# A change to a kernel

A Trainium2 kernel in raw Bass. Each change is traced through the code before it is run; then its result is given, and at the end why.

## The inputs

From the reference program:

~~~python
kernel_name = 'mk_xattn_seq_d2_seqx_r8_9f6288'
~~~

The reference program's inputs, by name, type and shape:

~~~text
x: float32 [8, 128, 256]
ctx_2048: float32 [8, 128, 256]
mask_Bx1xSxS2_ff0: float32 [8, 1, 128, 128]
mask_BxS2_ik0: int32 [8, 128]
L0_xattn_Wq: float32 [256, 256]
L0_xattn_bq: float32 [256]
L0_xattn_Wk: float32 [256, 64]
L0_xattn_bk: float32 [64]
L0_xattn_Wv: float32 [256, 64]
L0_xattn_bv: float32 [64]
L0_xattn_Wo: float32 [256, 256]
L0_xattn_bo: float32 [256]
L0_xattn_gamma: float32 [256]
L0_xattn_beta: float32 [256]
L1_xattn_q_w: float32 [256, 256]
L1_xattn_q_b: float32 [256]
L1_xattn_kv_w: float32 [256, 512]
L1_xattn_kv_b: float32 [512]
L1_xattn_out_w: float32 [256, 256]
L1_xattn_out_b: float32 [256]
L1_xattn_postnorm_w: float32 [256]
L1_xattn_mlp_w1: float32 [256, 1024]
L1_xattn_mlp_b1: float32 [1024]
L1_xattn_mlp_w2: float32 [1024, 256]
L1_xattn_mlp_b2: float32 [256]
~~~

## The kernel

This version passes the check below. Parts that the changes do not touch are left out, as marked.

~~~python
from contextlib import ExitStack
import concourse.bass as bass
from concourse import mybir
F32 = mybir.dt.float32
BF16 = mybir.dt.bfloat16
I32 = mybir.dt.int32
ALU = mybir.AluOpType
ACT = mybir.ActivationFunctionType
AX = mybir.AxisListType
NB, S, H = 8, 128, 256
T = NB * S
HC = H // 128
NH0, KV0, D0 = 32, 8, 8
G0 = NH0 // KV0
NH1, D1 = 16, 16
F = 4 * H
FC = F // 128
BIAS_VALUES = HC + 1 + HC + HC + FC
BV_VALUES = KV0 * D0 + H
ROW_VALUES = BV_VALUES + 6 * H
SCALE0 = float(D0) ** -0.5
SCALE1 = 1.0 / D1
EPS = 1e-6
BANKS = 8
LOWEST = -3.0e38
MASKED = -1.0e30
UNITS = 2 * NB
MASK_ROW, MAX_ROW, ROWS = 96, 97, 100
HALF_COL1 = (8 * S, 0)
PAIRS = ((0, 0, 3), (3, 1, 2), (5, 2, 1))
JOB = [(kind, m, b, n) for b, n in ((0, 1), (1, 3), (4, 4)) for kind, m in (("q0", 0), ("q0", 1), ("k0", 0))]
JOB += [("k1", m, b, 4) for b in (0, 4) for m in range(2)]
JOBS0 = len(JOB)
JOBS_L0 = 9
JOB_BUFS = 3
PV_SLOTS, TURN_SLOTS = ((0, 2), (0, 3)), ((1, 3), (1, 5))
LEAD = 1
HIDDEN_AT = {(16, 0): (0,), (16, 2): (1,), (16, 3): (2,), (16, 6): (3,), (16, 7): (4,), (17, 0): (5, 6), (17, 7): (7,)}
QUERY_BLOCKS, KEY_BLOCKS = (0, 1, 2, 0, 1, 0), (2, 1, 0, 1, 0, 0)
BLOCKS = len(KEY_BLOCKS)
QUERY_RUNS, KEY_RUNS = ((0, 3, 0), (3, 2, 0), (5, 1, 0)), ((0, 3, 0), (3, 2, 1), (5, 1, 2))
def cross_attention_layers(nc, xT, x, cT, mask, key_mask, biases, rows, wq0, wk0, wv, wo0, wq1, wk1, wo1, w1, w2, out):
    ctx = ExitStack()
    with ctx:
        def sb(name, shape, dt=F32):
            return ctx.enter_context(nc.sbuf_tensor(name, shape, dt))
        def bank(name):
            return ctx.enter_context(nc.psum_tensor(name, [128, 512], F32))
        def sem(name):
            return ctx.enter_context(nc.semaphore(name))
        q0_parts = nc.dram_tensor("q0_parts", [NB, 3, H, S], BF16, kind="Internal").ap()
        k0_parts = nc.dram_tensor("k0_parts", [NB, 3, KV0 * D0, S], BF16, kind="Internal").ap()
        q1_parts = nc.dram_tensor("q1_parts", [NB, BLOCKS, H, S], BF16, kind="Internal").ap()
        k1_parts = nc.dram_tensor("k1_parts", [2, NB, BLOCKS, H, S], BF16, kind="Internal").ap()
        key_bias_dram = nc.dram_tensor("key_bias_dram", [NB, S], BF16, kind="Internal").ap()
# ... lines 56 to 59 left out
        c_cols = probs[:, 1, HC * T:2 * HC * T].rearrange("p (c t) -> p c t", c=HC)
        wq0_sb, wo0_sb = sb("wq0_sb", [128, HC, H]), sb("wo0_sb", [128, HC, H])
        wk0_sb = sb("wk0_sb", [128, HC, KV0 * D0])
        wv_sb = sb("wv_sb", [128, HC, KV0 * D0 + H])
# ... lines 64 to 94 left out
        attn_cols = sb("attn_cols", [128, HC, S])
        y, y_scaled = sb("y", [128, H]), sb("y_scaled", [128, H])
        stats, mean_var = sb("stats", [128, 6]), sb("mean_var", [128, 2])
        mean_sq, spread, inv_std = sb("mean_sq", [128, 1]), sb("spread", [128, 1]), sb("inv_std", [128, 1])
        normed = sb("normed", [128, 2, H])
        latent_cols = sb("latent_cols", [128, HC, S])
        resid1 = sb("resid1", [128, NB, H])
        resid2 = sb("resid2", [128, NB, H])
        normed_cols = sb("normed_cols", [128, HC, T])
        result = sb("result", [128, 2, H])
        s1_bank = [bank("s1_bank0"), bank("s1_bank1")]
        s2_bank = [bank("s2_bank0"), bank("s2_bank1")]
        pv_bank, ot_bank = bank("pv_bank"), bank("ot_bank")
        m0_bank, m1_bank = bank("m0_bank"), bank("m1_bank")
        h_bank, o_bank = s1_bank + s2_bank, [m0_bank, m1_bank, pv_bank, ot_bank]
        job_bank = [ot_bank, s2_bank[0], s2_bank[1], pv_bank]
        ld_wq0, ld_wk0, ld_wk1, ld_wv = (sem(n) for n in ("ld_wq0", "ld_wk0", "ld_wk1", "ld_wv"))
        ld_x = {0: sem("ld_x0"), 1: sem("ld_x1"), 4: sem("ld_x4")}
        ld_c = {0: sem("ld_c0"), 1: sem("ld_c1"), 4: sem("ld_c4")}
        ld_bias, ld_bv, ld_rows, ld_wo0, ld_w1l, ld_mlp, ld_keym = (sem(n) for n in (
            "ld_bias", "ld_bv", "ld_rows", "ld_wo0", "ld_w1l", "ld_mlp", "ld_keym"))
        consts, bias_scaled, stacks_init, zeroed = sem("consts"), sem("bias_scaled"), sem("stacks_init"), sem("zeroed")
        key_bias_ready, key_bias_stored = sem("key_bias_ready"), sem("key_bias_stored")
        job_mm, job_staged, job_rest, job_mid, job_split = (sem(n) for n in (
            "job_mm", "job_staged", "job_rest", "job_mid", "job_split"))
        job_stored = [sem(f"job_stored{n}") for n in range(JOB_BUFS)]
        vctx_mm, vctx_sb, vlat_mm, vlat_sb, v_ready = (sem(n) for n in (
            "vctx_mm", "vctx_sb", "vlat_mm", "vlat_sb", "v_ready"))
        stack_ld = [[sem(f"stack_ld{par}{half}") for half in range(2)] for par in range(2)]
        ld_mask, ld_resid, mask_ready, mask_rows_ready = (sem(n) for n in (
            "ld_mask", "ld_resid", "mask_ready", "mask_rows_ready"))
# ... lines 126 to 140 left out
        def iterate(eng, step):
            for i in (-1, 0, 1):
                step(i, i % 2, layers(i))
            with eng.Fori(0, 2) as pair:
                step(pair * 2 + 2, 0, layers(2))
                step(pair * 2 + 3, 1, layers(3))
            for i in (6, 7, 8, 9):
                step(i, i % 2, layers(i))
            with eng.Fori(0, 2) as pair:
                step(pair * 2 + 10, 0, layers(10))
                step(pair * 2 + 11, 1, layers(11))
            for i in (14, 15, 16, 17):
                step(i, i % 2, layers(i))
        def layers(i):
            return [(u // NB if 0 <= u < UNITS else None) for u in (i + 1, i, i - 1, i - 2, i + 2)]
        def need(eng, semaphore, count):
            if not isinstance(count, int) or count > 0:
                eng.wait_ge(semaphore, count)
        def alone(eng):
            eng.sem_inc(passed, 1)
        stored_jobs = [stored_before(JOBS0 + (n - JOBS0) % JOB_BUFS) for n in range(JOB_BUFS)]
        def job_views(j):
            kind, m, b, n = JOB[j]
            rows = KV0 * D0 if kind == "k0" else 128
            whole = [t[0:rows, j % JOB_BUFS, 0:n * S].rearrange("c (b t) -> c b t", b=n) for t in (staged, rest)]
            part = part_store[0:rows, j % JOB_BUFS, 0:n * 3 * S].rearrange("c (b p t) -> c b p t", b=n, p=3)
            return whole[0], whole[1], [part[:, :, p, :] for p in range(3)]
        def at(u, size=1):
            return bass.ds(u, size)
        def stack_need(eng, u, par, layer, half):
            if layer == 0:
                n = (u - par) * (16 * 6 // 2) + 16 * 6
            else:
                n = (u - par - NB) * (16 * 3 // 2) + (16 * 6 * NB // 2 + 16 * 3)
            need(eng, stack_ld[par][half], n)
        block = ctx.enter_context(nc.Block())
        @block.sync
        def _(sp):
            def load_columns(b, n):
                cols = slice(b * S, (b + n) * S)
                sp.dma_start(x_cols[:, :, cols], xT[:, :, cols]).then_inc(ld_x[b], 16)
                if b == 0:
                    sp.dma_start(wq0_sb[:, :, :], wq0).then_inc(ld_wq0, 16)
                sp.dma_start(c_cols[:, :, cols], cT[:, :, cols]).then_inc(ld_c[b], 16)
# ... lines 185 to 190 left out
            sp.dma_start(wk1_sb[:, :, :], wk1).then_inc(ld_wk1, 16)
            sp.dma_start(bv_row, rows[:, 0:BV_VALUES].broadcast_to([128, BV_VALUES])).then_inc(ld_bv, 16)
            def store_job(j):
                kind, m, b, n = JOB[j]
                rows = KV0 * D0 if kind == "k0" else 128
                sp.wait_ge(job_split, j + 1)
                if kind == "k1":
                    for block, p in enumerate(KEY_BLOCKS):
                        sp.dma_start(k1_parts[0, b:b + n, block, m * 128:(m + 1) * 128, :].rearrange("b c t -> c b t"),
                                     job_views(j)[2][p]).then_inc(job_stored[j % JOB_BUFS], 16)
                    return
                dst = q0_parts if kind == "q0" else k0_parts
                sp.dma_start(dst[b:b + n, :, m * 128:m * 128 + rows, :].rearrange("b p c t -> c (b p) t"),
                             part_store[0:rows, j % JOB_BUFS, 0:n * 3 * S].rearrange("c (x t) -> c x t", t=S)).then_inc(job_stored[j % JOB_BUFS], 16)
            def store_latents(b):
                for n in range(2):
                    dst = q1_parts[at(b), :, :, :] if n == 0 else k1_parts[1, at(b), :, :, :]
                    sp.wait_ge(job_split, b * 2 + (JOBS0 + 1 + n))
                    alone(sp)
                    for first, count, place in (QUERY_RUNS, KEY_RUNS)[n]:
                        sp.dma_start(dst[:, first:first + count, :, :].rearrange("o p (m c) t -> c (o p m) t", c=128),
                                     parts_lat[:, n, place:place + count, :].rearrange("c p (m t) -> c (p m) t", m=HC)).then_inc(job_stored[n + 1], 16)
            def load_stack(v, par, layer, half):
                need(sp, s2_ready, (v - 2) * BANKS + 4 * (half + 1))
                alone(sp)
                if layer == 0:
                    done = (1 if v == 0 else 2 if v < 4 else 3) if isinstance(v, int) else 3
                    for n in range(JOB_BUFS):
                        sp.wait_ge(job_stored[n], 16 * done)
                    alone(sp)
                    qn, kn = 16 * S, 4 * S
                    for first, part, n in PAIRS:
                        src = q0_parts[at(v), part:part + 1, :, :].rearrange("o c (d h) t -> (o c) d (h t)", d=D0)
                        sp.dma_start(q_stack[first * D0:(first + n) * D0, par, half * qn:(half + 1) * qn],
                                     src[:, :, half * qn:(half + 1) * qn].broadcast_to([n, D0, qn])).then_inc(stack_ld[par][half], 16)
                        src = k0_parts[at(v), 0:n, :, :].rearrange("o c (d h) t -> (o c) d (h t)", d=D0)
                        sp.dma_start(k_stack[first * D0:(first + n) * D0, par, half * kn:(half + 1) * kn],
                                     src[:, :, half * kn:(half + 1) * kn]).then_inc(stack_ld[par][half], 16)
                else:
                    b = v - NB
# ... lines 231 to 238 left out
                    k_halves = k_stack[:, par, :].rearrange("r (c x) -> r c x", c=2)
                    src = q1_parts[at(b), :, :, :].rearrange("o p (d h) t -> (o p d) (h t)", d=D1)
                    sp.dma_start(q_stack[0:BLOCKS * D1, par, cols], src[:, half * n8:(half + 1) * n8]).then_inc(stack_ld[par][half], 16)
                    src = k1_parts[:, at(b), :, :, :].rearrange("a o p (d h) t -> (o p d) a (h t)", d=D1)
                    sp.dma_start(k_halves[0:BLOCKS * D1, :, cols], src[:, :, half * n8:(half + 1) * n8]).then_inc(stack_ld[par][half], 16)
                    sp.wait_ge(key_bias_stored, 16)
                    sp.dma_start(k_stack[MASK_ROW:MASK_ROW + 1, par, cols],
                                 key_bias_dram[at(b), :].rearrange("o (a s) -> o a s", a=1).broadcast_to([1, 8, S])).then_inc(stack_ld[par][half], 16)
            for j in range(3):
                store_job(j)
            sp.wait_ge(stacks_init, 1)
            load_stack(0, 0, 0, 0)
            sp.dma_start(mask_all[:, :, :], mask.rearrange("b q s -> q b s")).then_inc(ld_mask, 16)
            for j in range(3, 5):
                store_job(j)
            load_stack(0, 0, 0, 1)
            store_job(5)
            sp.dma_start(key_mask_sb[:, :], key_mask).then_inc(ld_keym, 16)
            sp.wait_ge(stacks_init, 2)
            for half in range(2):
                load_stack(1, 1, 0, half)
            for j in range(6, JOBS_L0 - 1):
                store_job(j)
            def step(i, par, lay):
                l1, l2, lpv, lpr, lld = lay
                if lld is not None and not i_is(i, -1):
                    load_stack(i + 2, par, lld, 0)
                if l1 is not None:
                    if i_is(i, -1):
                        sp.wait_ge(query_row_set, 2)
                    sp.wait_ge(max_cols_sb, i + 2)
                    heads = NH1 if l1 else NH0
                    sp.dma_start(q_stack[MAX_ROW:MAX_ROW + 3, 1 - par, 0:heads * S],
                                 max_cols[0:3 * heads, :]).then_inc(max_rows, 16)
                if lld is not None and not i_is(i, -1):
                    load_stack(i + 2, par, lld, 1)
                if lpr == 0:
                    store_latents(i - 2)
                if i_is(i, UNITS - 2):
                    sp.dma_start(w1_sb[:, :, :], w1).then_inc(ld_mlp, 16)
                    sp.dma_start(w2_sb[:, :, :], w2).then_inc(ld_mlp, 16)
                if i_is(i, 1):
                    for j in range(JOBS_L0 + 2, JOBS0):
                        store_job(j)
                if i_is(i, -1):
                    store_job(JOBS_L0 - 1)
                    sp.dma_start(resid0[:, :, :], x.rearrange("b q c -> q b c")).then_inc(ld_resid, 16)
                    sp.dma_start(rows_sb[:, BV_VALUES:], rows[:, BV_VALUES:].broadcast_to([128, ROW_VALUES - BV_VALUES])).then_inc(ld_rows, 16)
                    store_job(JOBS_L0)
                    sp.wait_ge(key_bias_ready, 1)
                    sp.dma_start(key_bias_dram, key_bias[:, :]).then_inc(key_bias_stored, 16)
                    sp.dma_start(wq1_sb[:, :, :], wq1).then_inc(ld_w1l, 16)
                    sp.dma_start(wo1_sb[:, :, :], wo1).then_inc(ld_w1l, 16)
                if i_is(i, 0):
                    sp.dma_start(wo0_sb[:, :, :], wo0).then_inc(ld_wo0, 16)
                    store_job(JOBS_L0 + 1)
            iterate(sp, step)
            for b in range(NB):
                sp.wait_ge(result_ready, b + 1)
                sp.dma_start(out[b], result[:, b % 2, :]).then_inc(stored[b % 2], 16)
            for par in range(2):
                sp.wait_ge(stored[par], 16 * NB // 2)
        @block.gpsimd
        def _(pool):
            pool.sem_inc(resid12_ready, 3)
            pool.memset(ident[:, :], 0.0).then_inc(zeroed, 1)
            pool.wait_ge(zeroed, 1)
            pool.affine_select(out=ident[:, :], in_=ident[:, :], compare_op=ALU.not_equal, fill=1.0,
                               base=0, pattern=[[-1, 128]], channel_multiplier=1).then_inc(consts, 1)
            pool.wait_ge(consts, 1)
            pool.tensor_copy(ident_bf[:, :], ident[:, :]).then_inc(consts, 1)
# ... lines 310 to 314 left out
            pool.memset(v1_ones[:, :, :, :, :], 1.0).then_inc(consts, 1)
            def split(j):
                staged_b, rest_b, part = job_views(j)
                pool.wait_ge(job_staged, j + 1)
                pool.wait_ge(job_split, j)
                pool.tensor_tensor(rest_b, staged_b, part[0], ALU.subtract).then_inc(job_rest, 1)
                pool.wait_ge(job_rest, j + 1)
                pool.tensor_copy(part[1], rest_b).then_inc(job_mid, 1)
                pool.wait_ge(job_mid, j + 1)
                pool.tensor_tensor(part[2], rest_b, part[1], ALU.subtract).then_inc(job_split, 1)
            pool.wait_ge(ld_mask, 16)
            pool.tensor_copy(mask_rows[:, 0, :], mask_all[:, 0, :]).then_inc(mask_rows_ready, 1)
            pool.wait_ge(consts, 5)
            def step(i, par, lay):
# ... lines 329 to 333 left out
                if l1 == 0:
# ... lines 335 to 337 left out
                    pool.tensor_copy(mask_sb[:, 1 - par, :], mask_all[:, at(i + 1), :].rearrange("q o s -> q (o s)")).then_inc(mask_ready, 1)
                if i_is(i, -1):
                    for j in range(JOBS_L0, JOBS_L0 + 2):
                        split(j)
                if l2 is not None:
                    need(pool, pv_ready, (i - 1) * 2)
                    alone(pool)
                    if l2 == 0:
                        pool.wait_ge(vctx_sb, NB)
                        pool.tensor_copy(v0_ones[:, par, :, 0:D0],
                                         v_ctx[:, at(i), 0:KV0 * D0].rearrange("p o (k d) -> p (o k) d", d=D0)).then_inc(v_ready, 1)
                    else:
                        pool.tensor_copy(v1_ones[:, par, 0, :, 0:D1],
                                         v_ctx[:, at(i - NB), KV0 * D0:].rearrange("p o (k d) -> p (o k) d", d=D1))
                        pool.wait_ge(vlat_sb, i - NB + 1)
                        alone(pool)
                        pool.tensor_copy(v1_ones[:, par, 1, :, 0:D1],
                                         v_lat[:, at(i - NB), :].rearrange("p o (k d) -> p (o k) d", d=D1)).then_inc(v_ready, 1)
                if i_is(i, 0):
                    pool.wait_ge(ld_resid, 16)
                    pool.wait_ge(ld_rows, 16)
                    for b in range(NB):
                        pool.tensor_tensor(resid0[:, b, :], resid0[:, b, :], bo0_row, ALU.add).then_inc(resid0_ready, 1)
                if i_is(i, 0) or i_is(i, 1):
                    split(JOBS0 - 2 + i)
                if lpr == 0:
                    pool.wait_ge(normed_ready, i - 1)
                    for resid, row in ((resid1, bo1_row), (resid2, b2_row)):
                        pool.tensor_tensor(resid[:, at(i - 2), :].rearrange("p o c -> p (o c)"), normed[:, par, :],
                                           row, ALU.add).then_inc(resid12_ready, 1)
                    for n in range(2):
                        j = (i - 2) * 2 + JOBS0 + n
                        pool.wait_ge(job_rest, j + 1)
                        alone(pool)
                        pool.tensor_copy(lat_part[n][1], rest_lat[:, n, :]).then_inc(job_mid, 1)
                        pool.wait_ge(job_mid, j + 1)
                        pool.tensor_tensor(lat_part[n][2], rest_lat[:, n, :], lat_part[n][1], ALU.subtract).then_inc(job_split, 1)
                if lpv is not None:
                    pool.wait_ge(moments, i)
                    alone(pool)
                    if lpv == 0:
                        pool.tensor_scalar(spread[:, :], mean_var[:, 1:2], EPS, None, ALU.add).then_inc(spread_ready, 1)
                    else:
                        pool.tensor_scalar(spread[:, :], mean_sq[:, :], 1.0 / H, EPS, ALU.mult, ALU.add).then_inc(spread_ready, 1)
                    pool.wait_ge(spread_ready, i)
                    pool.tensor_tensor(inv_std[:, :], spread[:, :], minus_half[:, :], ALU.pow).then_inc(std_ready, 1)
            iterate(pool, step)
        @block.tensor
        def _(pe):
            def project(out_ap, w, cols, m, n):
                for c in range(HC):
                    mm = pe.matmul(out_ap, w[:, c, m * 128:m * 128 + n], cols(c), start=(c == 0), stop=(c == HC - 1))
                return mm
            def job(j):
                kind, m, b, n = JOB[j]
                pe.wait_ge({"q0": ld_wq0, "k0": ld_wk0, "k1": ld_wk1}[kind], 16)
                pe.wait_ge((ld_x if kind == "q0" else ld_c)[b], 16)
                need(pe, job_staged, j - 3)
                w = {"q0": wq0_sb, "k0": wk0_sb, "k1": wk1_sb}[kind]
                src = x_cols if kind == "q0" else c_cols
                rows = KV0 * D0 if kind == "k0" else 128
                project(job_bank[j % 4][0:rows, 0:n * S], w, lambda c: src[:, c, b * S:(b + n) * S], m, rows).then_inc(job_mm, 1)
            def ctx_values(b):
                if b == 0:
                    pe.wait_ge(ld_wv, 16)
                need(pe, vctx_sb, b - 1)
                for c in range(HC):
                    mm = pe.matmul((m0_bank, m1_bank)[b % 2][:, 0:KV0 * D0 + H], c_cols[:, c, b * S:(b + 1) * S], wv_sb[:, c, :],
                                   start=(c == 0), stop=(c == HC - 1))
                mm.then_inc(vctx_mm, 1)
            def pass1(u, par, layer, k):
                if k % 4 == 0:
                    stack_need(pe, u, par, layer, k // 4)
                need(pe, max_ready, u * BANKS + (k - 1))
                dst = s1_bank[k % 2]
                if layer == 0:
                    for g in range(G0):
# ... lines 415 to 424 left out
            def maxima_turned(u, layer, lpr):
                heads = NH1 if layer else NH0
                pe.wait_ge(max_split, u + 1)
                if isinstance(u, int) and u == 0:
                    pe.wait_ge(consts, 2)
                    pe.wait_ge(vctx_sb, NB - 1)
                if lpr == 0:
                    pe.wait_ge(job_staged, (u - 3) * 2 + JOBS0 + 2)
                elif lpr == 1:
                    pe.wait_ge(xT_sb, u - 2)
# ... lines 435 to 437 left out
            def pass2(u, par, layer, k):
                if k == 0:
                    pe.wait_ge(max_rows, u * 16 + 16)
                    if isinstance(u, int) and u == 0:
                        pe.wait_ge(job_staged, JOBS0 - 2)
                need(pe, p_ready, u * BANKS + (k - 1))
                dst = s2_bank[k % 2]
                if layer == 0:
                    if k == 0:
# ... lines 447 to 449 left out
                                  start=(g == 0), stop=False)
                    mm = pe.matmul(dst[:, :], k_stack[0:ROWS, par, k * S:(k + 1) * S],
                                   q_stack[0:ROWS, par, k * 512:(k + 1) * 512], start=False, stop=True)
                else:
                    hg, c = k // 2, k % 2
                    for g in range(4):
                        col = col1(4 * hg + g)
                        mm = pe.matmul(dst[:, g * S:(g + 1) * S], k_stack[0:ROWS, par, c * NH1 * S + col:c * NH1 * S + col + S],
                                       q_stack[0:ROWS, par, col:col + S], start=True, stop=True)
                mm.then_inc(s2_ready, 1)
            def values(u, par, layer, half):
                pe.wait_ge(p_ready, u * BANKS + 4 * (half + 1))
                if half == 0:
                    pe.wait_ge(v_ready, u + 1)
                    if isinstance(u, int) and u == 0:
                        pe.wait_ge(job_staged, JOBS0)
                need(pe, o_sb, u * 2 + half)
                if layer == 0:
                    for j in range(4):
                        kv = 4 * half + j
                        mm = pe.matmul(pv_bank[32 * j:32 * j + 32, :], v0_ones[:, par, kv, :], probs[:, par, kv * 512:(kv + 1) * 512],
                                       start=True, stop=True)
                else:
                    for e in range(2):
                        hg = 2 * half + e
                        for c in range(2):
                            for j in range(4):
                                mm = pe.matmul(pv_bank[32 * j:32 * j + 32, e * S:(e + 1) * S], v1_ones[:, par, c, 4 * hg + j, :],
                                               probs[:, par, (2 * hg + c) * 512 + j * S:(2 * hg + c) * 512 + (j + 1) * S],
                                               start=(c == 0), stop=(c == 1))
                mm.then_inc(pv_ready, 1)
            def values_turned(u, layer, half):
                pe.wait_ge(o_sb, u * 2 + half + 1)
                need(pe, attn_ready, u * 2 + half)
                for g in range(2 if layer else 4):
                    mm = pe.transpose(ot_bank[:, g * S:(g + 1) * S], o_cols[:, half, g * S:(g + 1) * S], ident[:, :])
                mm.then_inc(oT_ready, 1)
            def attention_turned(u, more_max):
                pe.wait_ge(attn_ready, u * 2 + 2)
                if more_max:
                    pe.wait_ge(max_cols_sb, u + 3)
                else:
                    need(pe, xT_sb, u)
                for m in range(HC):
                    mm = pe.transpose(m0_bank[:, m * S:(m + 1) * S], attn[:, m * 128:(m + 1) * 128], ident[:, :])
                mm.then_inc(attnT_ready, 1)
            def out_projection(u, layer, lpr):
                pe.wait_ge(attnT_sb, u + 1)
                pe.wait_ge(ld_w1l if layer else ld_wo0, 32 if layer else 16)
                if lpr == 0:
                    pe.wait_ge(vlat_sb, u)
                elif lpr == 1:
                    pe.wait_ge(y_ready, u)
                w = wo1_sb if layer else wo0_sb
                for c in range(HC):
                    mm = pe.matmul(m1_bank[:, 0:H], attn_cols[:, c, :], w[:, c, :], start=(c == 0), stop=(c == HC - 1))
                mm.then_inc(wo_ready, 1)
            def result_turned(u, par):
                pe.wait_ge(normed_ready, u + 1)
                pe.wait_ge(attnT_sb, u + 1)
                for m in range(HC):
                    mm = pe.transpose(m0_bank[:, m * S:(m + 1) * S], normed[:, par, m * 128:(m + 1) * 128], ident[:, :])
                mm.then_inc(xT_ready, 1)
            def latent_queries(b):
                pe.wait_ge(xT_sb, b + 1)
                pe.wait_ge(ld_w1l, 32)
                need(pe, y_ready, b + 1)
                for m in range(HC):
                    mm = project(m1_bank[:, m * S:(m + 1) * S], wq1_sb, lambda c: latent_cols[:, c, :], m, 128)
                mm.then_inc(job_mm, 1)
            def latent_keys(b):
                for m in range(HC):
                    mm = project(m0_bank[:, m * S:(m + 1) * S], wk1_sb, lambda c: latent_cols[:, c, :], m, 128)
                mm.then_inc(job_mm, 1)
            def latent_values(b):
                pe.wait_ge(job_staged, b * 2 + JOBS0 + 1)
                for c in range(HC):
                    mm = pe.matmul(m1_bank[:, 0:H], latent_cols[:, c, :], wv_sb[:, c, KV0 * D0:], start=(c == 0), stop=(c == HC - 1))
                mm.then_inc(vlat_mm, 1)
            def hidden(n):
                half, m = n // FC, n % FC
                if n == 0:
                    pe.wait_ge(ld_mlp, 32)
                    pe.wait_ge(max_ready, UNITS * BANKS)
                    pe.wait_ge(p_ready, UNITS * BANKS)
                if m == 0:
                    pe.wait_ge(xT_sb, NB + (half + 1) * NB // 2)
                need(pe, h_ready, n - 3)
                project(h_bank[n % 4][:, :], w1_sb, lambda c: normed_cols[:, c, half * 512:(half + 1) * 512], m, 128).then_inc(h_mm, 1)
            def mlp_out(b):
                if b == 0:
# ... lines 541 to 554 left out
            pe.sem_inc(vlat_mm, 1)
            for j in range(JOBS_L0):
                job(j)
            def step(i, par, lay):
# ... lines 559 to 561 left out
                for k in range(BANKS):
# ... lines 563 to 569 left out
                    if k == 3 and lpr == 0:
                        latent_queries(i - 2)
                    if i_is(i, -1):
                        pass1(0, 0, 0, k)
                        if k == 7:
                            maxima_turned(0, 0, None)
                        ctx_values(k)
                        if k % 2:
                            job(JOBS_L0 + k // 2)
                    elif l1 is not None and banks[k]:
                        pass1(i + 1, 1 - par, l1, banks[k][0])
                    if lpv is not None:
                        if k in PV_SLOTS[lpv]:
                            values(i - 1, 1 - par, lpv, PV_SLOTS[lpv].index(k))
                        if k in TURN_SLOTS[lpv]:
                            values_turned(i - 1, lpv, TURN_SLOTS[lpv].index(k))
                    if not i_is(i, -1) and l1 is not None:
                        for n in banks[k][1:]:
                            pass1(i + 1, 1 - par, l1, n)
                    if k == 3 and lpr == 0:
                        latent_keys(i - 2)
                    if k == 4 and lpr == 0:
                        latent_values(i - 2)
                    if k == 5 and not i_is(i, -1) and l1 is not None:
                        maxima_turned(i + 1, l1, lpr)
                    if k == 6 and lpv is not None:
                        attention_turned(i - 1, l1 is not None)
                    if k == 7 and lpv is not None:
                        out_projection(i - 1, lpv, lpr)
                    for n in HIDDEN_AT.get((i, k), ()) if isinstance(i, int) else ():
                        hidden(n)
            iterate(pe, step)
            for n in range(FC, 2 * FC):
                hidden(n)
            for b in range(NB):
                mlp_out(b)
        @block.scalar
        def _(act):
            def stage(j):
                kind, m, b, n = JOB[j]
                rows = KV0 * D0 if kind == "k0" else 128
                if j == 0:
                    act.wait_ge(bias_scaled, 1)
                    act.wait_ge(ld_bias, 16)
                act.wait_ge(job_mm, j + 1)
                need(act, job_split, j - 2)
                need(act, job_stored[j % JOB_BUFS], stored_before(j))
                bias = {"q0": bq0_sb[:, m:m + 1], "k0": bk0_sb[0:rows], "k1": bk1_sb[:, m:m + 1]}[kind]
                scale = SCALE0 if kind == "q0" else 1.0
                src = job_bank[j % 4][0:rows, 0:n * S].rearrange("c (b t) -> c b t", b=n)
                staged_b, _, part = job_views(j)
                act.activation(staged_b, src, ACT.Identity, bias=bias, scale=scale)
                act.activation(part[0], src, ACT.Identity, bias=bias, scale=scale).then_inc(job_staged, 1)
            def stage_latents(b, n):
                j = b * 2 + (JOBS0 + n)
                act.wait_ge(job_mm, j + 1)
                act.wait_ge(job_split, j - 1)
                act.wait_ge(job_stored[n + 1], b * 48 + stored_jobs[n + 1])
                bias, scale = (bq1_sb, SCALE1) if n == 0 else (bk1_sb, 1.0)
                src = (m1_bank, m0_bank)[n]
                for m in range(HC):
                    act.activation(staged_lat[:, n, m * S:(m + 1) * S], src[:, m * S:(m + 1) * S], ACT.Identity,
                                   bias=bias[:, m:m + 1], scale=scale)
                    last = act.activation(lat_part[n][0][:, m * S:(m + 1) * S], src[:, m * S:(m + 1) * S], ACT.Identity,
                                          bias=bias[:, m:m + 1], scale=scale)
                last.then_inc(job_staged, 1)
            def maxima_out(u, layer):
                n = 3 * (NH1 if layer else NH0)
                act.wait_ge(maxT_ready, u + 1)
                need(act, max_rows, u * 16)
                act.copy(max_cols[0:n, :], m0_bank[0:n, 0:S]).then_inc(max_cols_sb, 1)
            def exponentials(u, par, k):
                act.wait_ge(s2_ready, u * BANKS + (k + 1))
                if k % 4 == 0:
                    need(act, pv_ready, (u - 2) * 2 + k // 4 + 1)
                act.activation(probs[:, par, k * 512:(k + 1) * 512], s2_bank[k % 2][:, :], ACT.Exp).then_inc(p_ready, 1)
            def values_out(u, layer, half):
                n = 256 if layer else 512
                act.wait_ge(pv_ready, u * 2 + half + 1)
                need(act, oT_ready, u * 2 + (half - 1))
                act.copy(o_cols[:, half, 0:n], pv_bank[:, 0:n]).then_inc(o_sb, 1)
            def attention_out(u):
                act.wait_ge(attnT_ready, u + 1)
                need(act, wo_ready, u)
                act.copy(attn_cols[:, :, :], m0_bank[:, 0:H].rearrange("p (m t) -> p m t", m=HC)).then_inc(attnT_sb, 1)
            def result_out(u, layer):
                act.wait_ge(xT_ready, u + 3)
                src = m0_bank[:, 0:H].rearrange("p (m t) -> p m t", m=HC)
                if layer == 0:
                    need(act, vlat_mm, u + 1)
                    act.copy(latent_cols[:, :, :], src).then_inc(xT_sb, 1)
                else:
                    act.copy(normed_cols[:, :, bass.ds((u - NB) * S, S)], src).then_inc(xT_sb, 1)
            def query_rows(par):
                act.activation(q_stack[96:128, par, :], ident[96:128, 0:1].broadcast_to([32, NH0 * S]), ACT.Identity,
                               scale=0.0, bias=1.0).then_inc(query_row_set, 1)
            act.wait_ge(consts, 1)
            query_rows(0)
            for j in range(3):
                stage(j)
            query_rows(1)
            for j in range(3, 6):
                stage(j)
            def gelu(n):
                act.wait_ge(h_mm, n + 1)
                if n % FC == 0:
                    act.wait_ge(pv_ready, 2 * UNITS - (2 if n == 0 else 0))
                half, m = n // FC, n % FC
                act.activation(probs[:, half, m * 512:(m + 1) * 512], h_bank[n % 4][:, :], ACT.Gelu_apprx_tanh,
                               bias=b1_sb[:, m:m + 1]).then_inc(h_ready, 1)
            def constant_rows(par):
                n0, n1 = KV0 * S, 2 * NH1 * S
                some = ident[96:128, 0:1]
                act.activation(k_stack[96:128, par, n0:n1], some.broadcast_to([32, n1 - n0]), ACT.Identity,
                               scale=0.0, bias=1.0).then_inc(rows_one, 1)
                act.wait_ge(rows_one, par + 1)
                act.activation(k_stack[MASK_ROW:MASK_ROW + 1, par, n0:n1], some[0:1].broadcast_to([1, n1 - n0]), ACT.Identity,
                               scale=0.0, bias=0.0).then_inc(rows_set, 1)
            def step(i, par, lay):
                l1, l2, lpv, lpr, lld = lay
                for k in range(BANKS):
                    if l2 is not None:
                        exponentials(i, par, k)
                    if i_is(i, -1) and k in (0, 4):
                        constant_rows(k // 4)
                    elif i_is(i, -1) and k < 5:
                        stage(5 + k)
                    if i_is(i, 0) and k in (2, 7):
                        stage(JOBS0 - (2 if k == 2 else 1))
                    if k == 2 and lpr is not None:
                        result_out(i - 2, lpr)
                    if lpv is not None and k in PV_SLOTS[lpv]:
                        values_out(i - 1, lpv, PV_SLOTS[lpv].index(k))
                    if k == 3 and lpr == 0:
                        stage_latents(i - 2, 0)
                    if k == 4 and lpr == 0:
                        stage_latents(i - 2, 1)
                    if k == (7 if i_is(i, -1) else 5) and l1 is not None:
                        maxima_out(i + 1, l1)
                    if i_is(i, -1) and k == 7:
                        stage(JOBS_L0)
                        stage(JOBS_L0 + 1)
                    if k == 6 and lpv is not None:
                        attention_out(i - 1)
                    for n in HIDDEN_AT.get((i, k), ()) if isinstance(i, int) else ():
                        gelu(n)
            iterate(act, step)
# ... lines 717 to 719 left out
        def _(dve):
            def init_stacks(par):
                n = KV0 * S
                dve.memset(k_stack[0:96, par, 0:n].bitcast(F32), 0.0)
                dve.memset(k_stack[96:128, par, 0:n], 1.0).then_inc(stacks_ones, 1)
                dve.memset(q_stack[0:96, par, :].bitcast(F32), 0.0)
                dve.wait_ge(stacks_ones, par + 1)
                dve.memset(k_stack[MASK_ROW:MASK_ROW + 1, par, 0:n].bitcast(F32), 0.0).then_inc(stacks_init, 1)
            def split(j):
                staged_b, rest_b, part = job_views(j)
                dve.wait_ge(job_staged, j + 1)
                dve.tensor_tensor(rest_b, staged_b, part[0], ALU.subtract).then_inc(job_rest, 1)
                dve.wait_ge(job_rest, j + 1)
                dve.tensor_copy(part[1], rest_b).then_inc(job_mid, 1)
                dve.wait_ge(job_mid, j + 1)
                dve.tensor_tensor(part[2], rest_b, part[1], ALU.subtract).then_inc(job_split, 1)
            def latent_rest(b, n):
                j = b * 2 + (JOBS0 + n)
                dve.wait_ge(job_staged, j + 1)
                dve.wait_ge(job_split, j - 1)
                dve.tensor_tensor(rest_lat[:, n, :], staged_lat[:, n, :], lat_part[n][0], ALU.subtract).then_inc(job_rest, 1)
            def context_values(b):
                dve.wait_ge(vctx_mm, b + 1)
                if b == 0:
                    dve.wait_ge(ld_bv, 16)
                n = KV0 * D0 + H
                dve.tensor_tensor(v_ctx[:, b, :], (m0_bank, m1_bank)[b % 2][:, 0:n], bv_row, ALU.add).then_inc(vctx_sb, 1)
            def maxima(u, par, layer, k):
                dve.wait_ge(s1_ready, u * BANKS + (k + 1))
                if k == 0:
                    need(dve, max_split, u)
                    if layer == 0:
                        dve.wait_ge(mask_rows_ready, u + 1)
                if layer == 0:
                    alone(dve)
# ... lines 755 to 763 left out
            def normalise(u, layer, half):
# ... lines 765 to 767 left out
                if layer == 0:
                    turned = ot_bank[:, :].rearrange("q (g j e) -> q j g e", g=G0, j=4)
                    dst = attn[:, half * 128:(half + 1) * 128].rearrange("q (j g d) -> q j g d", j=4, g=G0)
                    d, n = D0, 16
                    inv = inv_sum[:, half, 0:16].rearrange("q (j g a) -> q j g a", j=4, g=G0)
                    shape = [128, 4, G0, D0]
                else:
                    turned = ot_bank[:, 0:2 * S].rearrange("q (e j c) -> q e j c", e=2, j=4)
                    dst = attn[:, half * 128:(half + 1) * 128].rearrange("q (e j d) -> q e j d", e=2, j=4)
                    d, n = D1, 8
# ... lines 778 to 782 left out
            def residual_sum(u, par, layer):
                dve.wait_ge(wo_ready, u + 1)
                need(dve, normed_ready, u)
                if layer == 0:
                    dve.wait_ge(resid0_ready, NB)
                    dve.tensor_tensor(y[:, :], m1_bank[:, 0:H], resid0[:, at(u), :].rearrange("q o c -> q (o c)"), ALU.add).then_inc(y_ready, 1)
                    dve.wait_ge(y_ready, u + 1)
                    dve.bn_stats(stats[:, :], y[:, :]).then_inc(bn_done, 1)
# ... lines 791 to 793 left out
                else:
                    dve.wait_ge(resid12_ready, 2 * NB + 3)
                    dve.tensor_tensor(y[:, :], m1_bank[:, 0:H], resid1[:, at(u - NB), :].rearrange("p o c -> p (o c)"), ALU.add).then_inc(y_ready, 1)
                    dve.wait_ge(y_ready, u + 1)
                    dve.tensor_tensor_reduce(y_scaled[:, :], y[:, :], y[:, :], 1.0, 0.0, ALU.mult, ALU.add, mean_sq[:, :]).then_inc(moments, 1)
# ... lines 799 to 811 left out
            def norm(u, par, layer):
                dve.wait_ge(std_ready, u + 1)
                dve.wait_ge(xT_ready, u + 1)
                if layer == 0:
                    dve.wait_ge(resid12_ready, u * 2 + 1)
                    dve.scalar_tensor_tensor(y_scaled[:, :], y[:, :], mean_var[:, 0:1], gamma_row, ALU.subtract, ALU.mult).then_inc(scaled_ready, 1)
                    dve.wait_ge(scaled_ready, u + 1)
                    dve.scalar_tensor_tensor(normed[:, par, :], y_scaled[:, :], inv_std[:, 0:1], beta_row, ALU.mult, ALU.add).then_inc(normed_ready, 1)
                else:
                    dve.scalar_tensor_tensor(normed[:, par, :], y[:, :], inv_std[:, 0:1], post_row, ALU.mult, ALU.mult).then_inc(normed_ready, 1)
            init_stacks(0)
            for j in range(3):
                split(j)
            init_stacks(1)
            for j in range(3, 6):
                split(j)
            def step(i, par, lay):
                l1, l2, lpv, lpr, lld = lay
                for k in range(BANKS):
                    if i_is(i, -1):
                        maxima(0, 0, 0, k)
                        if k == 7:
# ... lines 834 to 859 left out
            for b in range(NB):
                dve.wait_ge(mlp_mm, b + 1)
                need(dve, stored[b % 2], 16 * (b // 2))
                dve.tensor_tensor(result[:, b % 2, :], [m0_bank, m1_bank, pv_bank, ot_bank][b % 4][:, 0:H], resid2[:, b, :], ALU.add).then_inc(result_ready, 1)
def stored_before(j):
    return sum(16 * (BLOCKS if JOB[e][0] == "k1" else 1) for e in range(j % JOB_BUFS, j, JOB_BUFS))
def pieces(tile, widths):
    starts = [sum(widths[:n]) for n in range(len(widths))]
    return [tile[:, a:a + w] for a, w in zip(starts, widths)]
def col1(h):
    return HALF_COL1[h // 8] + (h % 8) * S
def i_is(i, n):
    return isinstance(i, int) and i == n
def kernel(**inputs):
# ... lines 874 to 877 left out
    def cols(w):
        return np.ascontiguousarray(w.reshape(-1, 128, w.shape[1]).transpose(1, 0, 2))
    def tokens(v):
        return cols(v.reshape(T, H).T)
    def d_major(w, heads, d):
        return w.reshape(-1, heads, d).transpose(0, 2, 1).reshape(-1, heads * d)
    kv_w = a["L1_xattn_kv_w"].reshape(H, NH1, D1, 2)
    kv_b = a["L1_xattn_kv_b"].reshape(1, NH1, D1, 2)
    def column(v):
        return cols(v.reshape(-1, 1))[:, :, 0]
# ... lines 888 to 891 left out
    rows = [a["L0_xattn_bv"], kv_b[..., 1], a["L0_xattn_bo"], a["L0_xattn_gamma"], a["L0_xattn_beta"],
            a["L1_xattn_out_b"], a["L1_xattn_postnorm_w"], a["L1_xattn_mlp_b2"]]
# ... lines 894 to 905 left out
    for name, v in arrays.items():
        v = np.ascontiguousarray(v)
        feed[f"in_{name}"] = v
        args.append(nc.dram_tensor(f"in_{name}", v.shape, mybir.dt.from_np(v.dtype), kind="ExternalInput").ap())
    out = nc.dram_tensor("out_0", (NB, S, H), F32, kind="ExternalOutput").ap()
# ... lines 911 to 914 left out
~~~

## The check

Each version is built for the chip and then run in the instruction-level simulator with its race detector on. The run must end, and the outputs must be finite and agree with the reference within bounds. A version can fail by a data race, a semaphore race, a deadlock, NaN or inf, wrong values, a read of memory that it has not written, or a refusal by the build. The simulator fills memory that was never written with NaN and refuses most reads of bytes that still belong to an earlier tile.

## Change 1, to the kernel above

~~~diff
--- before.py
+++ after.py
@@ -107,7 +107,7 @@
         pv_bank, ot_bank = bank("pv_bank"), bank("ot_bank")
         m0_bank, m1_bank = bank("m0_bank"), bank("m1_bank")
         h_bank, o_bank = s1_bank + s2_bank, [m0_bank, m1_bank, pv_bank, ot_bank]
-        job_bank = [ot_bank, s2_bank[0], s2_bank[1], pv_bank]
+        job_bank = [(ot_bank, s2_bank[0], s2_bank[1], pv_bank)[j % 4] for j in range(JOBS0 - 1)] + [m1_bank]
         ld_wq0, ld_wk0, ld_wk1, ld_wv = (sem(n) for n in ("ld_wq0", "ld_wk0", "ld_wk1", "ld_wv"))
         ld_x = {0: sem("ld_x0"), 1: sem("ld_x1"), 4: sem("ld_x4")}
         ld_c = {0: sem("ld_c0"), 1: sem("ld_c1"), 4: sem("ld_c4")}
@@ -284,14 +284,14 @@
                     store_job(JOBS_L0 - 1)
                     sp.dma_start(resid0[:, :, :], x.rearrange("b q c -> q b c")).then_inc(ld_resid, 16)
                     sp.dma_start(rows_sb[:, BV_VALUES:], rows[:, BV_VALUES:].broadcast_to([128, ROW_VALUES - BV_VALUES])).then_inc(ld_rows, 16)
-                    store_job(JOBS_L0)
                     sp.wait_ge(key_bias_ready, 1)
                     sp.dma_start(key_bias_dram, key_bias[:, :]).then_inc(key_bias_stored, 16)
+                if i_is(i, 0):
+                    sp.dma_start(wo0_sb[:, :, :], wo0).then_inc(ld_wo0, 16)
                     sp.dma_start(wq1_sb[:, :, :], wq1).then_inc(ld_w1l, 16)
                     sp.dma_start(wo1_sb[:, :, :], wo1).then_inc(ld_w1l, 16)
-                if i_is(i, 0):
-                    sp.dma_start(wo0_sb[:, :, :], wo0).then_inc(ld_wo0, 16)
-                    store_job(JOBS_L0 + 1)
+                    for j in range(JOBS_L0, JOBS_L0 + 2):
+                        store_job(j)
             iterate(sp, step)
             for b in range(NB):
                 sp.wait_ge(result_ready, b + 1)
@@ -358,8 +358,8 @@
                     pool.wait_ge(ld_rows, 16)
                     for b in range(NB):
                         pool.tensor_tensor(resid0[:, b, :], resid0[:, b, :], bo0_row, ALU.add).then_inc(resid0_ready, 1)
-                if i_is(i, 0) or i_is(i, 1):
-                    split(JOBS0 - 2 + i)
+                if i_is(i, 0):
+                    split(JOBS0 - 2)
                 if lpr == 0:
                     pool.wait_ge(normed_ready, i - 1)
                     for resid, row in ((resid1, bo1_row), (resid2, b2_row)):
@@ -381,6 +381,8 @@
                         pool.tensor_scalar(spread[:, :], mean_sq[:, :], 1.0 / H, EPS, ALU.mult, ALU.add).then_inc(spread_ready, 1)
                     pool.wait_ge(spread_ready, i)
                     pool.tensor_tensor(inv_std[:, :], spread[:, :], minus_half[:, :], ALU.pow).then_inc(std_ready, 1)
+                if i_is(i, 1):
+                    split(JOBS0 - 1)
             iterate(pool, step)
         @block.tensor
         def _(pe):
@@ -393,10 +395,12 @@
                 pe.wait_ge({"q0": ld_wq0, "k0": ld_wk0, "k1": ld_wk1}[kind], 16)
                 pe.wait_ge((ld_x if kind == "q0" else ld_c)[b], 16)
                 need(pe, job_staged, j - 3)
+                if j == JOBS0 - 1:
+                    pe.wait_ge(vctx_sb, NB)
                 w = {"q0": wq0_sb, "k0": wk0_sb, "k1": wk1_sb}[kind]
                 src = x_cols if kind == "q0" else c_cols
                 rows = KV0 * D0 if kind == "k0" else 128
-                project(job_bank[j % 4][0:rows, 0:n * S], w, lambda c: src[:, c, b * S:(b + n) * S], m, rows).then_inc(job_mm, 1)
+                project(job_bank[j][0:rows, 0:n * S], w, lambda c: src[:, c, b * S:(b + n) * S], m, rows).then_inc(job_mm, 1)
             def ctx_values(b):
                 if b == 0:
                     pe.wait_ge(ld_wv, 16)
@@ -462,7 +466,7 @@
                 if half == 0:
                     pe.wait_ge(v_ready, u + 1)
                     if isinstance(u, int) and u == 0:
-                        pe.wait_ge(job_staged, JOBS0)
+                        pe.wait_ge(job_staged, JOBS0 - 1)
                 need(pe, o_sb, u * 2 + half)
                 if layer == 0:
                     for j in range(4):
@@ -496,6 +500,8 @@
             def out_projection(u, layer, lpr):
                 pe.wait_ge(attnT_sb, u + 1)
                 pe.wait_ge(ld_w1l if layer else ld_wo0, 32 if layer else 16)
+                if isinstance(u, int) and u == 0:
+                    pe.wait_ge(job_staged, JOBS0)
                 if lpr == 0:
                     pe.wait_ge(vlat_sb, u)
                 elif lpr == 1:
@@ -616,7 +622,7 @@
                 need(act, job_stored[j % JOB_BUFS], stored_before(j))
                 bias = {"q0": bq0_sb[:, m:m + 1], "k0": bk0_sb[0:rows], "k1": bk1_sb[:, m:m + 1]}[kind]
                 scale = SCALE0 if kind == "q0" else 1.0
-                src = job_bank[j % 4][0:rows, 0:n * S].rearrange("c (b t) -> c b t", b=n)
+                src = job_bank[j][0:rows, 0:n * S].rearrange("c (b t) -> c b t", b=n)
                 staged_b, _, part = job_views(j)
                 act.activation(staged_b, src, ACT.Identity, bias=bias, scale=scale)
                 act.activation(part[0], src, ACT.Identity, bias=bias, scale=scale).then_inc(job_staged, 1)
@@ -694,8 +700,8 @@
                         constant_rows(k // 4)
                     elif i_is(i, -1) and k < 5:
                         stage(5 + k)
-                    if i_is(i, 0) and k in (2, 7):
-                        stage(JOBS0 - (2 if k == 2 else 1))
+                    if (i_is(i, 0) and k == 2) or (i_is(i, 1) and k == 5):
+                        stage(JOBS0 - 2 + i)
                     if k == 2 and lpr is not None:
                         result_out(i - 2, lpr)
                     if lpv is not None and k in PV_SLOTS[lpv]:
@@ -736,7 +742,7 @@
             def latent_rest(b, n):
                 j = b * 2 + (JOBS0 + n)
                 dve.wait_ge(job_staged, j + 1)
-                dve.wait_ge(job_split, j - 1)
+                dve.wait_ge(job_split, j - n)
                 dve.tensor_tensor(rest_lat[:, n, :], staged_lat[:, n, :], lat_part[n][0], ALU.subtract).then_inc(job_rest, 1)
             def context_values(b):
                 dve.wait_ge(vctx_mm, b + 1)
~~~

### Trace

1. The hunks in order.
 - `job_bank` becomes a 13-entry list. Jobs 0 to 11 keep `j % 4`; job 12 moves from `ot_bank` to `m1_bank`.
 - SP: the stores of jobs 9 and 10 and the `wq1`/`wo1` loads move into step 0, after `wo0`. Touched: `job_stored[0]`, `job_stored[1]`, `ld_w1l`.
 - Pool: `split(12)` moves from mid step 1 to the end of step 1, behind `std_ready`.
 - PE `job`: job 12 waits `vctx_sb >= 8`; indexing is `job_bank[j]`.
 - PE `values(0)`: the wait drops from `job_staged` 13 to 12.
 - PE `out_projection(0)`: new wait `job_staged >= 13`.
 - ACT: `stage(12)` reads `job_bank[j]` and moves from step 0, k=7 to step 1, k=5.
 - DVE `latent_rest`: the `job_split` threshold goes from `j - 1` to `j - n`.

2. Constants. Jobs 0..8 are layer 0. Jobs 9 and 10 are k1 with b=0, and 11 and 12 are k1 with b=4, so `JOBS0` = 13 and the list has 12+1 entries. Bank 9 is `s2_bank[0]`, 10 `s2_bank[1]`, 11 `pv_bank`, 12 `m1_bank`. Job 12 has n=4, giving 512 fp32 columns: one full 2 KiB bank, legal for one matmul.

3. Does job 12 overwrite `ctx_values(7)` before DVE reads it? At step -1, k=7 the PE order is pass1, `maxima_turned(0)`, `ctx_values(7)` into `m1_bank`, `job(12)`. The wait `pe.wait_ge(vctx_sb, NB)` needs 8 increments, and the eighth is attached to the DVE add that reads `m1_bank`. The bank is quiet when job 12 starts, and its first matmul has `start=True`.

4. Can that wait hang? `context_values(7)` waits `vctx_mm >= 8`, incremented by `ctx_values(7)`, which PE issues before job 12. Its place in the DVE step is left out. `maxima_turned(0)` already needs 7 context values, and DVE's `maxima(0,0,0,7)` needs only pass1 of k=7. No printed line puts job 12 ahead of it, so no cycle is shown.

5. Who touches `m1_bank` until ACT reads it? In step 0 `lpv` and `lpr` are None, so there is no `out_projection` and no latent work. In step 1 `lpv` is 0 and `lpr` None: `out_projection(0)` writes `m1_bank` at k=7, behind `job_staged >= 13`, attached to the second activation of `stage(12)`. The first activation precedes it on ACT's FIFO, but completion deserves more than that: `attnT_sb >= 1` comes from `attention_out(0)`, two copies further down the same queue. The Trainium skill's PSUM page states that ScalarE's queue is strict FIFO, so both reads end before the signal. `latent_queries(0)` starts in step 2.

6. Is `values(0)` safe with 12? It writes `pv_bank`, which held job 11; `stage(11)` raises `job_staged` to 12. `values_turned(0)` writes `ot_bank`, last used by job 8, since job 12 has left it. `pass2(0)` still waits 11, covering jobs 9 and 10 in the s2 banks. The lower threshold matches the new banks, and keeping 13 would have hung PE at step 1, k=0 against a k=5 stage.

7. Does `stage(12)` hang in step 1? It waits `job_mm >= 13` (done in step -1), `job_split >= 10` (Pool, step -1) and `job_stored[0] >= stored_before(12)`. Jobs 0, 3, 6, 9 give 16+16+16+96 = 144. Store 9 is now in SP step 0, after `load_stack(2,...,1)`, which needs `s2_ready >= 8`, and `max_cols_sb >= 2` from ACT step 0, k=5. Neither depends on ACT step 1. Store 9 then waits `job_split >= 10` and its six DMAs go out. ACT at k=5 proceeds. The total 144 leaves no DMA of buffer 0 in flight, so the part buffer may be overwritten.

8. Other waits on the delayed stores: `stage(10)` needs `job_stored[1] >= 48` and `stage(11)` needs `job_stored[2] >= 48`, which are stores 7 and 8, issued before or in step -1. `load_stack(2)` and `load_stack(3)` wait 32, and `load_stack(4)` waits 48, already required by stages 9 to 11. `stage_latents(0,0)` waits `job_stored[1] >= 144`, satisfied by store 10 in step 0. The layer 1 stack loads come from step 6 on; their waits are left out.

9. The weights: `ld_w1l` still receives 32 in total and is waited at 32. First use is `latent_queries(0)` in step 2; SP reaches the loads in step 0. `ld_wo0` is needed at step 1, k=7, and its place is kept. No wait of `stage(12)` relies on the moved weights.

10. Does the moved `split(12)` form a cycle? Pool step 1 waits `moments >= 1`, from DVE `residual_sum(0)`, from `wo_ready`, from `out_projection(0)`, which needs `job_staged` 13. ACT supplies this at k=5 without needing `split(12)`. Pool then runs spread, pow and `split(12)`, whose waits are `job_staged >= 13`, `job_split >= 12` and its own increments. SP's `store_job(12)` waits 13 at the end of its step 1; what it holds back is SP's step 2: the loads for unit 4, the maxima of unit 3 and `store_latents(0)`. None of Pool step 1 needs those.

11. Can `job_rest` be met by the wrong increment? `split(12)` raises it to 13 and waits 13. `latent_rest(0,0)` on DVE raises it too. `std_ready` used to follow `split(12)` and thereby ordered the two; now it precedes it. The old threshold `j - 1` = 12 would let DVE increment while Pool waits. With n=0, j=13 the new wait is 13, so `split(12)` is complete. With n=1, j=14 it is 13 again. A middle case, b=3: n=0 gives j=19 and waits 19, all splits of b=2; n=1 waits 19. Last b=7: 27 and 27. Pool's splits for b-1 belong to its step b+1 and use only that step's rests, so no cycle arises. The semaphore race closes.

12. Does `stage_latents(0,0)` overwrite something `split(12)` still reads? ACT waits only `job_split >= 12`, so it may overlap. Job 12 uses index 12 % 3 = 0 of `staged`, `rest` and `part_store`. The latents wait on `job_stored[1]` and `job_stored[2]`, matching buffers 1 and 2 (13 % 3, 14 % 3). The definitions of `staged_lat` and `parts_lat` are left out; every printed guard fits buffers 1 and 2 or separate storage. `rest_lat` is written only after 13. No printed overlap.

13. `c_cols` lies in `probs[:, 1, 2048:4096]`. Job 12's reads stay in PE step -1, and `exponentials(1, 1, 4)` follows `s2_ready` of later PE matmuls, which complete in program order. Closed.

14. Weighing: the riskiest new access is job 12's result sitting in `m1_bank` across step 0 into step 1. It is closed by `vctx_sb >= NB` in front and `job_staged >= JOBS0` before `out_projection(0)`. The second risk, `job_rest`, is closed by `job_split, j - n`. Remaining doubt is the hidden place of `context_values(7)` and the hidden latent aliases. The forecast is a pass.

Verdict before the run: it passes the check (chance of passing: 86 in 100).

### Result

The version passed the check.

## Why change 1 passed

A near version failed with a semaphore race:

~~~text
SemaphoreRace: DVE (I-4393) increments semaphore 125:job_rest from 13 to 14 and is not ordered after Pool (I-801)'s wait for it >= 13, which can be met by Pool (I-799) (incremented it to 13) and also by this update: on hardware the wait may pass after either.
~~~

From that version to this one:

~~~diff
--- before.py
+++ after.py
@@ -743,5 +743,5 @@
                 j = b * 2 + (JOBS0 + n)
                 dve.wait_ge(job_staged, j + 1)
-                dve.wait_ge(job_split, j - 1)
+                dve.wait_ge(job_split, j - n)
                 dve.tensor_tensor(rest_lat[:, n, :], staged_lat[:, n, :], lat_part[n][0], ALU.subtract).then_inc(job_rest, 1)
             def context_values(b):
~~~

The tightest place is `job_rest`, raised by both Pool and DVE. Pool's `split(12)` raises it to 13 and then runs `pool.wait_ge(job_rest, j + 1)`, a wait for 13. DVE's `latent_rest(0, 0)` has j = 13 and raises it to 14.

Before the change, `split(12)` stood ahead of the first `std_ready` increment on Pool. The latent path needs that increment: `norm` waits `std_ready`, and its result leads through `xT_sb`, `latent_queries` and `stage_latents` to `job_staged` 14. Change 1 puts `split(12)` after that increment, so this protection is gone.

The near version kept `dve.wait_ge(job_split, j - 1)`, which is 12 here and met before `split(12)` ends. Its message names this pair: DVE's update from 13 to 14 is not ordered after Pool's wait for 13. With `j - n` the wait is 13, which only the last instruction of `split(12)` supplies, behind both of Pool's internal waits. For n = 1 the threshold stays j - 1.

The deciding rule stands behind the message: an increment that could also meet an earlier wait must be ordered after that wait or after the increments that the wait counted.

The other exposed place is job 12 in `m1_bank`. `pe.wait_ge(vctx_sb, NB)` guards its start, and `pe.wait_ge(job_staged, JOBS0)` guards the bank's reuse by `out_projection(0)`.

The trace in hindsight. The forecast was right. Step 11 decided it: it found that `std_ready` no longer orders the two `job_rest` users and that `j - n` does, and its thresholds 13, 19 and 27 recount correctly. Step 1 is false where it says "the stores of jobs 9 and 10 and the `wq1`/`wo1` loads move into step 0": `store_job(JOBS_L0 + 1)`, job 10, was already in step 0 after `wo0`; it only falls behind two weight loads and store 9. Step 4 rested on the left-out place of `context_values(7)`, and step 12 on the left-out definitions of the latent buffers. The pass settles both doubts for the simulator; a chip run is not run.

To carry over. When work on one engine is moved past a signal to another engine, check each semaphore both engines increment: the other engine's next increment must still be ordered after the moved work's wait or after the increments that this wait counts.
